# A change to a kernel

A Trainium2 kernel in raw Bass. Each change is traced through the code before it is run; then its result is given, and at the end why.

## The inputs

From the reference program:

~~~python
kernel_name = 'mk_flamingo_gated_d4_seqx_r8_dc3a0c'
~~~

The reference program's inputs, by name, type and shape:

~~~text
x: float32 [8, 128, 128]
ctx_1024: float32 [8, 128, 128]
_lenS2: int32 [8]
mask_BxSxS2_bf0: bool [8, 128, 128]
mask_BxSxS2_ik0: int32 [8, 128, 128]
g_xattn: float32 [4]
g_ffn: float32 [4]
L0_xattn_Wq: float32 [16, 64, 128]
L0_xattn_Wk: float32 [16, 64, 128]
L0_xattn_Wv: float32 [16, 64, 128]
L0_xattn_Wo: float32 [128, 1024]
L0_ffn_w_gate: float32 [512, 128]
L0_ffn_w_up: float32 [512, 128]
L0_ffn_w_down: float32 [128, 512]
L1_xattn_w_q: float32 [128, 128]
L1_xattn_w_k: float32 [128, 128]
L1_xattn_w_v: float32 [128, 128]
L1_xattn_w_o: float32 [128, 128]
L1_xattn_b_o: float32 [128]
L1_ffn_Wg: float32 [128, 8]
L1_ffn_W1: float32 [8, 128, 512]
L1_ffn_b1: float32 [8, 512]
L1_ffn_W2: float32 [8, 512, 128]
L1_ffn_b2: float32 [8, 128]
L2_xattn_W: float32 [128, 128]
L2_xattn_b: float32 [128]
L2_ffn_W_fc: float32 [512, 128]
L2_ffn_ln_w: float32 [512]
L2_ffn_ln_b: float32 [512]
L2_ffn_W_proj: float32 [128, 512]
L3_xattn_w_q: float32 [128, 128]
L3_xattn_b_q: float32 [128]
L3_xattn_w_k: float32 [128, 128]
L3_xattn_b_k: float32 [128]
L3_xattn_w_v: float32 [128, 128]
L3_xattn_b_v: float32 [128]
L3_xattn_w_o: float32 [128, 128]
L3_xattn_b_o: float32 [128]
L3_ffn_norm1_w: float32 [128]
L3_ffn_w1: float32 [512, 128]
L3_ffn_act_scale: float32 [1]
L3_ffn_act_bias: float32 [1]
L3_ffn_norm2_w: float32 [512]
L3_ffn_w2: float32 [128, 512]
~~~

## The kernel

This version passes the check below. Parts that the changes do not touch are left out, as marked.

~~~python
from contextlib import ExitStack
import concourse.bass as bass
from concourse import mybir
F32 = mybir.dt.float32
BF16 = mybir.dt.bfloat16
I32 = mybir.dt.int32
U8 = mybir.dt.uint8
U32 = mybir.dt.uint32
ALU = mybir.AluOpType
ACT = mybir.ActivationFunctionType
AX = mybir.AxisListType
P = 128
B = 8
N = B * P
H = 16
DK0 = 64
DK = P // H
GH = 4
G = H // GH
VW = DK + 1
VW0 = DK0 + 1
F = 512
FT = F // P
NE = 8
# ... lines 25 to 27 left out
SP_ = -(-CAP // SC)
SLOT = SC * SP_
# ... lines 30 to 35 left out
PACK_FIRST = dict(ctxT=N, wkT_1=P, wkT_3=P, wvT_13=2 * P, ident=P, ones=P, causal=P, hmask=GH, bk_3=1, bq_3=1, gates=8, x=N)
PACK_ATT0 = dict(wkT_0=H * DK0, wqT_0=H * DK0, wvT_0=H * DK0, woT_0=H * DK0)
PACK_REST = dict(kiota=P, utri=P, eiota=NE, piota=1, act_sb=2, lnw_2=FT, wg=NE, lnb_2=FT,
                 wqT_1=P, woT_1=P, wqT_3=P, woT_3=P, woT_2=P, bo_1=P, bo_2=P, bo_3=P)
PACK_FFN = dict(gateT=F, upT=F, downT=F, fcT=F, projT=F, w1T=F, w2T=F, nw1=P, nw2=F)
PACK_CTX = dict(ctx=N, b2T=NE)
PACKS = [PACK_FIRST, PACK_ATT0, PACK_REST, PACK_FFN, PACK_CTX]
# ... lines 43 to 48 stand in the diff
    def back(self, n):
        return Item(self.b - n, self.rep - n) if self.rep - n >= 0 else None
class Event:
    def __init__(self, sem, per, base):
        self.sem, self.per, self.base = sem, per, base
    def at(self, item, j=None):
        return self.per * item.b + (self.base + (self.per if j is None else j))
def steps_of(offsets):
    last = max(at + B + LAG[n] for n, at in offsets.items())
# ... lines 58 to 66 left out
def walk(eng, plan, stages, before={}, after={}, run=lambda layer, fn, it, *args: fn(it, *args)):
    def stage(layer, s, loop, lag, fn, *args):
        rep = s - lag
# ... lines 70 to 75 left out
    def slot(layer, s, entries, loop=None):
# ... lines 77 to 82 left out
    def single(layer, s, loop=None):
# ... lines 84 to 95 left out
        elif what[1] in stages:
# ... lines 97 to 105 left out
EXPERT_BUFS = 5
A0, F0, A1, ROUTE, MOE, A2, F2, A3, F3 = range(9)
LAG = [3, 2, 3, 1, 3, 3, 3, 3, 3]
KIND = ["att", "ffn", "att", "route", "moe", "att_2", "ffn_2", "att", "ffn"]
SIDE = [0, 1, 0, 1, None, 2, 3, 0, 1]
# ... lines 111 to 113 left out
def build(nc, packs, rows_d, mask0_d, mask1_d, lens_d, experts_d, xrows_d, yrows_d, out_d):
    with ExitStack() as ctx:
        def sb(name, shape, dt=F32):
            return ctx.enter_context(nc.sbuf_tensor(name, shape, dt))
# ... lines 118 to 128 left out
        col = {}
        packed = []
        for n, pack in enumerate(PACKS):
            tile = sb(f"pack{n}", [P, sum(pack.values())])
            packed.append(tile)
            at = 0
# ... lines 135 to 140 left out
        ident = col["ident"]
# ... lines 142 to 147 left out
        mask1_i32 = sb("mask1_i32", [P, B, P], I32)
        lens_i = sb("lens_i", [P, B], I32)
        lens_f = sb("lens_f", [P, B])
        qneg = sb("qneg", [P, B])
        neg0 = sb("neg0", [P, B, P], BF16)
# ... lines 153 to 160 stand in the diff
        stats_h = sb("stats_h", [P, 2, STATS])
        mv_h = sb("mv_h", [P, 2, 2])
        rstd = [sb(f"rstd{n}", [P, 2, 4]) for n in range(2)]
# ... lines 164 to 169 stand in the diff
        late = va0[:, :, :, :].rearrange("p k h n -> p (k h n)")
        at = 0
        def spare(*shape):
            nonlocal at
            n = 2
# ... lines 175 to 184 left out
            stats.append(spare(STATS))
            mv.append(spare(2))
            rstd.append(spare(4))
        prob2, probT2, mx2, rden2 = spare(P), spare(P), spare(2), spare(2)
        hid_f2, hT_f2 = qT[:, :, 0:F], qT[:, :, F:2 * F]
# ... lines 190 to 195 stand in the diff
        minus_half = sb("minus_half", [P, 1])[:, 0:1]
        minus_magic = sb("minus_magic", [P, 1])[:, 0:1]
        xm = sb("xm", [P, 2, P])
        xqT = sb("xqT", [P, 2, P], BF16)
        qs = sb("qs", [P, 2, 8])
# ... lines 201 to 212 left out
        xn_all = sb("xn_all", [P, B, P])
# ... lines 214 to 232 left out
        bank = [ctx.enter_context(nc.psum_tensor(f"bank{i}", [P, 512], F32)) for i in range(8)]
        S_BANK, T_BANK, O_BANK, R_BANK = (0, 1), (2, 3), (4, 5), (6, 7)
# ... lines 235 to 251 left out
        cleared = sem("cleared")
# ... lines 253 to 261 left out
        E = {
# ... lines 263 to 267 left out
            A2: events(A2, sum=2, ln=3, rs=2, xt=1, xt_sb=1, scores=1, shift=2, probs=1, probsT=1, probsT_sb=1, pv=1,
                       norm=2, ot=1, ot_sb=1, y=1, resid=1),
# ... lines 270 to 273 left out
        emptied = {
# ... lines 275 to 281 left out
            (F3, "xt"): ("xt_sb", 1), (F3, "up"): ("relu", 1), (F3, "ht"): ("ht_sb", 1), (F3, "y"): ("resid", 1),
            (F2, "xt"): ("xt_sb", 1), (F2, "up"): ("gelu", 1), (F2, "ht"): ("ht_sb", 1), (F2, "y"): ("resid", 1),
            (ROUTE, "xt"): ("xt_sb", 1), (ROUTE, "lg"): ("lg", 2), (ROUTE, "places"): ("row", 1),
            (MOE, "xt"): ("xt_sb", 1), (MOE, "y"): ("yt_sb", 1), (MOE, "yb"): ("y_sb", 2),
        }
        for a in (A0, A1, A3):
            for g in range(G):
# ... lines 289 to 294 stand in the diff
            emptied[a, "ot"] = ("ot_sb", 1)
            emptied[a, "y"] = ("resid", 1)
        for t in range(FT):
            emptied[MOE, f"h{t}"] = ("gelu", t + 1)
        def wait(eng, layer, name, item, j=None):
            if item is not None:
                ev = E[layer][name]
                eng.wait_ge(ev.sem, ev.at(item, j))
# ... lines 303 to 311 left out
        def _(sp):
# ... lines 313 to 356 left out
            for b in range(B):
                wait(sp, F3, "resid", Item(b, b))
                sp.dma_start(out_d[:, P * b:P * b + P], x_sb[:, b, :]).then_inc(stored, 16)
            sp.wait_ge(stored, 16 * B)
        @block.gpsimd
        def _(pool):
# ... lines 363 to 370 stand in the diff
            pool.tensor_copy(identb[:, :], ident).then_inc(pool_const, 1)
            pool.tensor_copy(onesb[:, :], ones).then_inc(pool_const, 1)
            def masks():
                pool.wait_ge(loaded[2], 16)
                pool.tensor_copy(utrib[:, :], col["utri"]).then_inc(pool_const, 1)
                pool.wait_ge(mask1_loaded, 16)
                pool.tensor_scalar(neg1[:, :, :], mask1_i32[:, :, :], 0.0, NEG, ALU.is_equal, ALU.mult).then_inc(pool_const, 1)
# ... lines 378 to 380 left out
                pool.tensor_scalar(qneg[:, :], lens_f[:, :], col["piota"], NEG, ALU.is_le, ALU.mult).then_inc(pool_const, 1)
                pool.wait_ge(pool_const, 7)
                for b in range(B):
                    pool.tensor_scalar(neg2[:, b, :], col["kiota"], lens_f[:, b:b + 1], qneg[:, b:b + 1], ALU.is_ge,
                                       ALU.mult).then_inc(pool_const, 1)
            def inverse_root(it, layer, name, out, src, scale, eps):
                ev = E[layer][name]
                pool.tensor_scalar(out, src, scale, eps, ALU.mult, ALU.add).then_inc(ev.sem, 1)
                pool.wait_ge(ev.sem, ev.at(it, 1))
                pool.tensor_tensor(out, out, minus_half, ALU.pow).then_inc(ev.sem, 1)
            def rs(it, layer):
                wait(pool, layer, "ln", it, 2)
# ... lines 393 to 396 left out
            def rms(it, src, j, v, n, name):
                wait(pool, F3, src, it, j)
                inverse_root(it, F3, name, v[:, it.k, 4:5], v[:, it.k, 0:1], 1.0 / n, 1e-8)
            def weigh(it):
                wait(pool, F3, "biased", it)
                wait(pool, F3, "ht", it.back(2))
                pool.tensor_tensor(hid2[:, it.k, :], hid[:, it.k, :], col["nw2"], ALU.mult).then_inc(E[F3]["hw"].sem, 1)
            def mask_keys(it, layer, kT):
                if it.rep == 0:
                    pool.wait_ge(kv_act, 2 if layer == A1 else 6)
# ... lines 407 to 411 left out
                wait(pool, layer, "scores", it.back(n))
                pool.tensor_tensor(k4[layer][:, it.b % n, :].rearrange("p (h t) -> p h t", h=GH),
                                   kT[:, bass.ds(it.b, 1), :].to_broadcast([P, GH, P]),
                                   col["hmask"].rearrange("p (h a) -> p h a", a=1).to_broadcast([P, GH, P]),
                                   ALU.mult).then_inc(E[layer]["k4"].sem, 1)
            def scatter(it):
# ... lines 418 to 420 left out
                for j in range(TOPK):
                    pool.indirect_dma_start(xrows_d, bass.IndirectOffsetOnAxis(ap=row_of[:, it.b, j:j + 1], axis=0),
                                            xn_all[:, it.b, :], None).then_inc(scattered, 16)
# ... lines 424 to 451 left out
        def _(act):
            def evac(dst, src, layer, name, **kw):
                act.activation(dst, src, ACT.Identity if kw else ACT.Copy, **kw).then_inc(E[layer][name].sem, 1)
            def xt_sb(it, layer):
                wait(act, layer, "xt", it)
                evac(xnT[SIDE[layer]][:, it.k, :], bank[bank_of_xt(layer)][:, 0:P], layer, "xt_sb")
            def exps(it, layer, g):
# ... lines 459 to 470 stand in the diff
            def q_sb(it, layer):
# ... lines 472 to 482 stand in the diff
                act.activation(prob2[:, it.k, :], bank[S_BANK[1]][:, 0:P], ACT.Exp, bias=mx2[:, it.k, 1:2],
                               scale=float(P) ** -0.5, accum_out=rden2[:, it.k, 1:2]).then_inc(E[A2]["probs"].sem, 1)
            def probsT_sb2(it):
                wait(act, A2, "probsT", it)
                evac(probT2[:, it.k, :], bank[O_BANK[it.k]][:, 0:P], A2, "probsT_sb")
# ... lines 488 to 490 left out
            def hq_sb(it, layer):
                wait(act, layer, "ht", it)
# ... lines 493 to 500 left out
            def up_sb(it):
                wait(act, F0, "up", it)
                wait(act, F0, "ht", it.back(2))
# ... lines 504 to 512 left out
            def hid3(it):
# ... lines 514 to 516 left out
                act.activation(hid[:, k, :], sg[:, k, :], ACT.Identity, bias=col["act_sb"][:, 1:2],
                               scale=col["act_sb"][:, 0:1]).then_inc(E[F3]["biased"].sem, 1)
# ... lines 519 to 525 left out
            def hT_sb2(it):
                wait(act, F2, "ht", it)
                evac(hT_f2[:, it.k, :], bank[bank_of_ht[F2]][:, :], F2, "ht_sb")
            def gelu_e(it):
                wait(act, MOE, "y", it.back(2))
                for t in range(FT):
                    wait(act, MOE, "h", it, t + 1)
                    act.activation(hT[:, it.k, t, :], bank[t][:, 0:SLOT], ACT.Gelu_apprx_tanh,
                                   bias=expert[it.b % EXPERT_BUFS][:, F + t:F + t + 1]).then_inc(E[MOE]["gelu"].sem, 1)
            def yt_sb(it):
                if it.rep == 0:
                    act.wait_ge(loaded[4], 16)
                wait(act, MOE, "yb", it.back(2))
                wait(act, MOE, "y", it)
                evac(yT[:, it.k, :], bank[O_BANK[it.k]][:, 0:SLOT], MOE, "yt_sb", bias=col["b2T"][:, it.b:it.b + 1])
            def kv_sb(n, c):
                kT, va = ((kT_1, va_1), (kT_3, va_3))[n]
                kw = dict(bias=col["bk_3"]) if n else {}
                half = slice(4 * (c % 2), 4 * (c % 2) + 4)
                act.wait_ge(kv_pe, 4 * n + c + 1)
                if c < 2:
# ... lines 547 to 553 stand in the diff
                    kv_sb(1, c)
            def prepare():
                act.wait_ge(loaded[0], 16)
                act.activation(tanh_g[:, :], col["gates"], ACT.Tanh).then_inc(gates_ready, 1)
                for c in range(4):
                    kv_sb(0, c)
            def route_exp():
                act.wait_ge(route_dve, 1)
                act.activation(w_tok[:, :, :], w_tok[:, :, :], ACT.Exp).then_inc(route_act, 1)
                kv3_sb()
            def attention(layer):
                return [
                    [(2, exps, layer, 3), (2, probsT_sb, layer, 2)],
                    [(3, ot_sb, layer), (1, exps, layer, 0), (2, probsT_sb, layer, 3)],
                    [(1, exps, layer, 1), (1, probsT_sb, layer, 0), (0, xt_sb, layer)],
                    [(1, exps, layer, 2), (1, probsT_sb, layer, 1), (0, q_sb, layer)]]
            stages = {
                A0: [[(2, exps, A0, 3), (2, probsT_sb, A0, 2), (0, k_sb, 0)],
                     [(1, exps, A0, 0), (2, probsT_sb, A0, 3), (0, k_sb, 1)],
# ... lines 573 to 582 stand in the diff
                F2: [[None, None], [], [(1, gelu2), None, None], [(0, xt_sb, F2), (2, hT_sb2)]],
                A3: [[(2, exps, A3, 3), None, (2, probsT_sb, A3, 2)],
                     [(3, ot_sb, A3), None, (1, exps, A3, 0), (2, probsT_sb, A3, 3), None],
                     [None, (1, exps, A3, 1), (1, probsT_sb, A3, 0), (0, xt_sb, A3), (1, probsT_sb, A3, 1)],
                     [(1, exps, A3, 2), (0, q_sb, A3)]],
# ... lines 588 to 594 stand in the diff
        def _(pe):
            def before_in_bank(layer, piece, b):
                mine = bank_of(layer, piece, b)
                here = order.index((layer, piece, b))
                return next((p for p in reversed(order[:here]) if bank_of(*p) == mine), None)
            def claim(it, layer, piece):
                found = before_in_bank(layer, piece, it.rep)
                if found is None:
                    return
                pl, pp, pb = found
                name, j = emptied[pl, pp]
                if pl != layer:
                    wait(pe, pl, name, Item(pb, pb), j)
                    if isinstance(it.b, int):
                        return
                    pl, pp, pb = before_in_bank(layer, piece, it.rep + 2)
                    pb -= 2
                    name, j = emptied[pl, pp]
                    assert pl == layer and E[layer][name].at(Item(pb, pb), j) > 0
                wait(pe, layer, name, Item(it.b + (pb - it.rep), pb), j)
# ... lines 615 to 633 left out
            def xt(it, layer):
                wait(pe, layer, "ln" if layer not in (F0, F3) else "quant", it)
                claim(it, layer, "xt")
                src = xn_all[:, it.b, :] if layer == ROUTE else (xm if layer in (F0, F3) else xn[SIDE[layer]])[:, it.k, :]
                pe.transpose(bank[bank_of_xt(layer)][:, 0:P], src, ident).then_inc(E[layer]["xt"].sem, 1)
            def row_scores0(it, c):
                for a in range(2):
# ... lines 641 to 644 left out
                    pe.matmul(bank[S_BANK[a]][:, :].rearrange("p (h t) -> p h t", h=GH), identb[:, :],
                              neg0[:, bass.ds(it.b, 1), :].to_broadcast([P, GH, P]), start=True, stop=False)
                wait(pe, A0, "q_sb", it, 1 + c)
                wait(pe, A0, "k_sb", it, 1 + c)
                for t in range(4):
# ... lines 650 to 656 stand in the diff
            def scores(it, layer, g):
                claim(it, layer, f"s{g}")
                out = bank[S_BANK[g % 2]]
                neg = {A1: neg1, A3: None}[layer]
                if neg is not None:
                    if g == 0 and it.rep == 0:
# ... lines 663 to 665 left out
                wait(pe, layer, "q_sb", it, g + 1)
                wait(pe, layer, "k4", it)
                mm_ = pe.matmul(out[:, :], qz[:, it.k, P * g:P * g + P], k4[layer][:, it.b % K4_BUFS[layer], :],
                                start=neg is None, stop=True)
                mm_.then_inc(E[layer]["scores"].sem, 1)
            def probsT(it, layer, g):
                wait(pe, layer, "probs", it, g + 1)
                claim(it, layer, f"t{g}")
                for j in range(GH):
                    mm_ = pe.transpose(bank[T_BANK[g % 2]][:, P * j:P * j + P], prob[:, g % 2, P * j:P * j + P], ident)
                mm_.then_inc(E[layer]["probsT"].sem, 1)
            def pv(it, layer, g):
                wait(pe, layer, "probsT_sb", it, g + 1)
                if layer == A0:
                    wait(pe, A0, "v_sb", it, 1 + g // 2)
                    claim(it, layer, f"pv{g}")
                elif g == 0:
                    claim(it, layer, "pv0")
                for j in range(GH):
                    h = GH * g + j
                    if layer == A0:
# ... lines 687 to 696 stand in the diff
                if it.rep == 0 and c == 0:
                    pe.wait_ge(att0_loaded["kqv".index(which)], 16)
                if which == "q" and c == 0:
                    wait(pe, A0, "xt_sb", it)
                claim(it, A0, piece)
                out = bank[bank_of(A0, piece, it.rep)]
                if which == "v":
                    mm_ = pe.matmul(out[:, :], ctxT[:, it.b, :], col["wvT_0"][:, 512 * c:512 * c + 512], start=True, stop=True)
                else:
                    w = col["wkT_0" if which == "k" else "wqT_0"]
                    for t in range(4):
                        rhs = ctxT[:, bass.ds(it.b, 1), :] if which == "k" else xnT[0][:, it.k:it.k + 1, :]
                        mm_ = pe.matmul(out[:, P * t:P * t + P].rearrange("p (a n) -> p a n", a=1),
                                        w[:, 512 * c + P * t:512 * c + P * t + P], rhs, start=True, stop=True)
                mm_.then_inc(E[A0][which + "ps"].sem, 1)
            def ot0(it, c):
                wait(pe, A0, "norm", it, 4 * c + 4)
# ... lines 714 to 716 left out
                for t in range(4):
                    mm_ = pe.transpose(out[:, P * t:P * t + P], o_n[:, it.k, 512 * c + P * t:512 * c + P * t + P], ident)
                mm_.then_inc(E[A0]["ot"].sem, 1)
            def y0(it):
                if it.rep == 0:
                    pe.wait_ge(att0_loaded[3], 16)
                wait(pe, A0, "ot_sb", it)
                claim(it, A0, "y")
                out = bank[R_BANK[1]][:, 0:P]
                for t in range(8):
                    mm_ = pe.matmul(out, oT[:, it.k, P * t:P * t + P], col["woT_0"][:, P * t:P * t + P],
                                    start=(t == 0), stop=(t == 7))
                mm_.then_inc(E[A0]["y"].sem, 1)
            def q(it, layer):
                wait(pe, layer, "xt_sb", it)
# ... lines 732 to 737 stand in the diff
                pe.transpose(bank[R_BANK[0]][:, 0:P], o_n[:, it.k, mine_of(layer)], ident).then_inc(E[layer]["ot"].sem, 1)
            def y(it, layer):
                n = {A1: 1, A2: 2, A3: 3}[layer]
# ... lines 741 to 747 stand in the diff
                claim(it, A2, "s")
                if it.rep == 0:
                    pe.wait_ge(pool_const, 7 + B)
                out = bank[S_BANK[1]][:, 0:P].rearrange("p (a n) -> p a n", a=1)
                pe.matmul(out, identb[:, :], neg2[:, bass.ds(it.b, 1), :], start=True, stop=False)
                pe.matmul(out, xnT[SIDE[A2]][:, it.k, :], ctxT[:, bass.ds(it.b, 1), :], start=False, stop=True
                          ).then_inc(E[A2]["scores"].sem, 1)
            def probsT2(it):
                wait(pe, A2, "probs", it)
                claim(it, A2, "t")
                pe.transpose(bank[O_BANK[it.k]][:, 0:P], prob2[:, it.k, :], ident).then_inc(E[A2]["probsT"].sem, 1)
            def pv2(it):
                wait(pe, A2, "probsT_sb", it)
                claim(it, A2, "pv")
                pe.matmul(bank[O_BANK[it.k]][:, 0:P].rearrange("p (a n) -> p a n", a=1), probT2[:, it.k, :],
                          ctx_tok[:, bass.ds(it.b, 1), :], start=True, stop=True).then_inc(E[A2]["pv"].sem, 1)
            def up(it, layer, piece, w, lhs):
                wait(pe, layer, "xt_sb", it)
# ... lines 766 to 768 left out
            def ht(it, layer):
                src = hid2 if layer != F2 else hid_f2
# ... lines 771 to 775 left out
                for t in range(FT):
                    mm_ = pe.transpose(bank[bank_of_ht[layer]][:, P * t:P * t + P], src[:, it.k, P * t:P * t + P], ident)
                mm_.then_inc(E[layer]["ht"].sem, 1)
            def y_ffn(it, layer, w):
# ... lines 780 to 784 left out
                src = hT_f2 if layer == F2 else hqT
                for t in range(FT):
                    mm_ = pe.matmul(out, src[:, it.k, P * t:P * t + P], w[:, P * t:P * t + P],
                                    start=(t == 0 and layer != F2), stop=(t == FT - 1))
                mm_.then_inc(E[layer]["y"].sem, 1)
            def logits(it):
                wait(pe, ROUTE, "xt_sb", it)
# ... lines 792 to 794 left out
            def xt_e(it):
                pe.wait_ge(x_loaded[it.b], 16)
                claim(it, MOE, "xt")
                for c in range(SC):
                    mm_ = pe.transpose(bank[R_BANK[0]][:, SP_ * c:SP_ * c + SP_], x_in[0:SP_, it.b, P * c:P * c + P],
                                       ident[0:SP_, 0:SP_])
                mm_.then_inc(E[MOE]["xt"].sem, 1)
            def hidden(it, piece):
# ... lines 803 to 806 left out
                if t == 0:
                    pe.wait_ge(expert_loaded[it.b], 16)
                    wait(pe, MOE, "xt_sb", it)
                pe.matmul(bank[t][:, 0:SLOT], expert[it.b % EXPERT_BUFS][:, P * t:P * t + P], xeT[:, it.k, :],
                          start=True, stop=True).then_inc(E[MOE]["h"].sem, 1)
            def down(it):
                claim(it, MOE, "y")
                w = expert[it.b % EXPERT_BUFS]
                for t in range(FT):
                    wait(pe, MOE, "gelu", it, t + 1)
                    mm_ = pe.matmul(bank[O_BANK[it.k]][:, 0:SLOT], w[:, F + FT + P * t:F + FT + P * t + P], hT[:, it.k, t, :],
                                    start=(t == 0), stop=(t == FT - 1))
                mm_.then_inc(E[MOE]["y"].sem, 1)
            def y_back(it):
                wait(pe, MOE, "yt_sb", it)
                claim(it, MOE, "yb")
                for c in range(SC):
                    mm_ = pe.transpose(bank[R_BANK[1]][0:SP_, P * c:P * c + P], yT[:, it.k, SP_ * c:SP_ * c + SP_], ident)
                mm_.then_inc(E[MOE]["yb"].sem, 1)
            def kv(n, c):
                first = 4 * (c % 2)
                out = bank[c]
                if c < 2:
                    mm_ = pe.matmul(out[:, :], col["wkT_3" if n else "wkT_1"],
                                    ctxT[:, first:first + 4, :].rearrange("p b t -> p (b t)"), start=True, stop=True)
                else:
                    if n:
                        pe.matmul(out[:, :].rearrange("p (b n) -> p b n", b=4), ones,
                                  crow[:, :].rearrange("p (a n) -> p a n", a=1).to_broadcast([P, 4, P]), start=True, stop=False)
                    for b in range(4):
                        mm_ = pe.matmul(out[:, P * b:P * b + P], ctxT[:, first + b, :], col["wvT_13"][:, P * n:P * n + P],
                                        start=not n, stop=(not n or b == 3))
                mm_.then_inc(kv_pe, 1)
            def kv3():
# ... lines 841 to 847 stand in the diff
                    if c == 3:
                        wait(pe, ROUTE, "lg", last)
                    kv(1, c)
            def prepare():
                pe.wait_ge(loaded[0], 16)
# ... lines 853 to 856 left out
            def weight_sums():
                pe.wait_ge(wsum_dve, len(TERNARY))
                wait(pe, A0, "v_sb", Item(2, 2))
                pe.matmul(bank[R_BANK[0]][:, 0:len(TERNARY)], ones, asum[:, :], start=True, stop=True).then_inc(wsum_pe, 1)
                pe.wait_ge(wsum_dve, len(TERNARY) + 1)
            def places(it):
# ... lines 863 to 867 left out
                pe.matmul(out, onesb[:, :], before_b[:, it.b, :], start=False, stop=True).then_inc(E[ROUTE]["places"].sem, 1)
            def fold():
                pe.wait_ge(tern_dve, 3 * len(TERNARY))
                wait(pe, MOE, "y_sb", Item(NE - 1, NE - 1))
                for t in range(FT):
                    mm_ = pe.matmul(bank[R_BANK[1]][0:1, 0:P], col["lnb_2"][:, t:t + 1], tern["projT"][:, P * t:P * t + P],
                                    start=(t == 0), stop=(t == FT - 1))
                mm_.then_inc(fold_pe, 1)
# ... lines 876 to 881 left out
            stages = {
                A0: [[(1, row_scores0, 0), (2, probsT, A0, 2), (3, ot0, 1), (2, pv, A0, 1), (0, proj0, 'k', 0)],
                     [(2, probsT, A0, 3), (0, proj0, 'k', 1), (3, y0), (2, pv, A0, 2), (0, xt, A0), (2, ot0, 0)],
                     [(1, probsT, A0, 0), (1, row_scores0, 1), (0, proj0, 'v', 0), (0, proj0, 'q', 0), (2, pv, A0, 3)],
                     [(1, probsT, A0, 1), (0, proj0, 'v', 1), (0, proj0, 'q', 1), (1, pv, A0, 0)]],
                F0: [[(2, y_ffn, F0, tern['downT']), (1, up, F0, 'up', tern['upT'][:, :], xqT)],
# ... lines 888 to 896 stand in the diff
                     [],
                     [],
                     []],
                A2: [[(3, ot, A2), (2, probsT2), (1, scores2), None], [], [(2, pv2), None, (3, y, A2)], [(0, xt, A2)]],
                F2: [[None, (3, y_ffn, F2, projw)],
# ... lines 902 to 913 left out
            def piece_name(layer, fn, args):
                if fn is xt:
                    return "xt"
                if fn in (scores, probsT, pv):
                    return {scores: "s", probsT: "t", pv: "pv"}[fn] + str(args[1])
                if fn is proj0:
                    return args[0] + str(args[1])
                if fn is ot0:
                    return f"ot{args[0]}"
                if fn is up:
# ... lines 924 to 930 stand in the diff
                if fn is row_scores0:
                    order.extend((layer, f"s{g}", it.rep) for g in (2 * args[0], 2 * args[0] + 1))
                else:
                    order.append((layer, piece_name(layer, fn, (it, *args)[1:]), it.rep))
            walk(None, PLAN, stages, run=note)
# ... lines 936 to 942 left out
        def _(dve):
            def chain(layer, name, it, start=0):
                ev = E[layer][name]
                count = [start]
                def do(ins, hold=True):
                    ins.then_inc(ev.sem, 1)
                    count[0] += 1
                    yield
                    if hold:
                        dve.wait_ge(ev.sem, ev.at(it, count[0]))
                return do
# ... lines 954 to 957 left out
            def ln_stats(it, layer):
# ... lines 959 to 963 left out
                else:
                    wait(dve, BEFORE[layer], "resid", it)
# ... lines 966 to 969 left out
            def ln(it, layer):
# ... lines 971 to 974 left out
                elif layer in PREVIOUS:
                    last = Item(B - 2 + k, B - 2 + k)
                    wait(dve, PREVIOUS[layer], "xt", last)
# ... lines 978 to 980 left out
                yield from do(dve.tensor_scalar(out, xs(it), mv[z][:, k, 0:1], rstd[z][:, k, 0:1], ALU.subtract, ALU.mult),
                   hold=layer in (F0, F3))
            def resid(it, layer):
# ... lines 984 to 986 left out
                dve.scalar_tensor_tensor(xs(it), out, tanh_g[:, n:n + 1], xs(it), ALU.mult, ALU.add
                                         ).then_inc(E[layer]["resid"].sem, 1)
            def resid_q(it, layer):
                wait(dve, layer, "y", it)
                scale = hs[:, it.k, 7:8]
                out = bank[bank_of_y[layer]][:, 0:P].rearrange("p (a n) -> p a n", a=1)
                dve.scalar_tensor_tensor(xs(it), out, scale, xs(it), ALU.mult, ALU.add).then_inc(E[layer]["resid"].sem, 1)
            def shifted(it, layer, g):
                src = bank[S_BANK[g % 2]][:, :].rearrange("p (h t) -> p h t", h=GH)
                m = mx[:, g % 2, :]
                wait(dve, layer, "scores", it, 2 * (g // 2) + 2 if layer == A0 else g + 1)
                do = chain(layer, "shifted", it, 2 * g)
                yield from do(dve.tensor_reduce(m, src, AX.X, ALU.max))
                if g >= 2 or it.rep >= 1:
                    wait(dve, layer, "probsT", it, g - 1)
# ... lines 1002 to 1007 stand in the diff
                dve.tensor_copy(va0[:, it.k, 8 * c:8 * c + 8, 0:DK0], bank[R_BANK[0]][:, :].rearrange(
                    "p (h n) -> p h n", h=8)).then_inc(E[A0]["v_sb"].sem, 1)
            def ot_sb0(it, c):
                wait(dve, A0, "ot", it, c + 1)
                if c == 0:
                    wait(dve, A0, "y", it.back(2))
                dve.tensor_copy(oT[:, it.k, 512 * c:512 * c + 512], bank[R_BANK[1]][:, :]).then_inc(E[A0]["ot_sb"].sem, 1)
            def norm0(it, g):
                src = bank[O_BANK[g % 2]][:, 0:GH * VW0].rearrange("p (h n) -> p h n", h=GH)
                wait(dve, A0, "pv", it, g + 1)
# ... lines 1018 to 1020 left out
                if g == 0:
                    wait(dve, A0, "ot", it.back(2))
                half = o_n[:, it.k, 512 * (g // 2):512 * (g // 2) + 512].rearrange("p (h a n) -> p h a n", h=GH, a=2)
                yield from do(dve.tensor_tensor(half[:, :, g % 2, :], src[:, :, 0:DK0], r.to_broadcast([P, GH, DK0]), ALU.mult), hold=False)
            def norm(it, layer):
                src = bank[O_BANK[it.k]][:, 0:H * VW].rearrange("p (h n) -> p h n", h=H)
                wait(dve, layer, "pv", it)
# ... lines 1028 to 1030 left out
                wait(dve, layer, "ot", it.back(2))
                yield from do(dve.tensor_tensor(o_n[:, it.k, 0:P].rearrange("p (h n) -> p h n", h=H), src[:, :, 0:DK],
                                     r.to_broadcast([P, H, DK]), ALU.mult), hold=False)
            def shift2(it):
                wait(dve, A2, "scores", it)
                wait(dve, A2, "probs", it.back(2))
# ... lines 1037 to 1039 left out
            def norm2(it):
                wait(dve, A2, "pv", it)
                wait(dve, A2, "probs", it)
                do = chain(A2, "norm", it)
                yield from do(dve.reciprocal(rden2[:, it.k, 0:1], rden2[:, it.k, 1:2]))
                wait(dve, A2, "ot", it.back(2))
                yield from do(dve.tensor_scalar(o_n[:, it.k, P:2 * P], bank[O_BANK[it.k]][:, 0:P], rden2[:, it.k, 0:1], None, ALU.mult),
                   hold=False)
# ... lines 1048 to 1106 left out
            def hid2_ln(it):
# ... lines 1108 to 1110 left out
                yield from do(dve.tensor_scalar(hid_f2[:, k, :], hid_f2[:, k, :], mv_h[:, k, 0:1], rstd[SIDE[F2]][:, k, 1:2], ALU.subtract, ALU.mult),
                   hold=False)
            def choose(it):
# ... lines 1114 to 1116 left out
                src = bank[T_BANK[1]][:, 0:NE]
# ... lines 1118 to 1125 left out
                                      ).then_inc(E[ROUTE]["before"].sem, 1)
# ... lines 1127 to 1129 left out
                                      ).then_inc(E[ROUTE]["before"].sem, 1)
            def row_numbers(it):
                wait(dve, ROUTE, "places", it)
# ... lines 1133 to 1148 left out
            def xeT_sb(it):
                wait(dve, MOE, "xt", it)
                wait(dve, MOE, "h", it.back(2))
                dve.tensor_copy(xeT[:, it.k, :], bank[R_BANK[0]][:, 0:SLOT]).then_inc(E[MOE]["xt_sb"].sem, 1)
            def y_sb(it):
                wait(dve, MOE, "yb", it)
                if it.b >= 2:
                    dve.wait_ge(y_stored[it.k], 16 * (it.b // 2))
                for rows, part in ((SP_, slice(0, P * (SC - 1))), (CAP - SP_ * (SC - 1), slice(P * (SC - 1), P * SC))):
                    dve.tensor_copy(y_out[0:rows, it.k, part], bank[R_BANK[1]][0:rows, part]).then_inc(E[MOE]["y_sb"].sem, 1)
# ... lines 1159 to 1167 left out
            class Count:
                def __init__(self, s):
                    self.s, self.n = s, 0
                def do(self, ins, hold=True):
                    ins.then_inc(self.s, 1)
                    self.n += 1
                    if hold:
                        dve.wait_ge(self.s, self.n)
            rt = Count(route_dve)
            sums, ternary = Count(wsum_dve), Count(tern_dve)
            def weights(it):
                for n in {1: range(0, 4), 2: range(4, 7)}.get(it.rep, ()):
                    dve.wait_ge(loaded[3], 16)
                    sums.do(dve.tensor_reduce(asum[:, n:n + 1], col[TERNARY[n]], AX.X, ALU.add, apply_absolute_value=True),
                            hold=False)
# ... lines 1183 to 1202 left out
            def fold():
# ... lines 1204 to 1210 left out
                fd.do(dve.tensor_copy(crow[0:1, :], bank[R_BANK[1]][0:1, 0:P]), hold=False)
            def prepare():
                dve.memset(minus_magic, -MAGIC).then_inc(prep_dve, 1)
                dve.memset(crow[:, :], 0.0).then_inc(crow_clear, 1)
                dve.wait_ge(loaded[0], 16)
                dve.wait_ge(mask0_loaded, 16)
# ... lines 1217 to 1223 stand in the diff
                    [[(1, shifted, layer, 0), (0, ln_stats, layer)]],
                    [[(1, shifted, layer, 1), (0, ln, layer)], (3, resid, layer)],
                    [(1, shifted, layer, 2)],
                    [[(1, shifted, layer, 3), (2, norm, layer)]]]
            stages = {
                A0: [[[(1, shifted, A0, 0), (0, ln_stats, A0)], (2, norm0, 1), (3, ot_sb0, 1)],
                     [[(1, shifted, A0, 1), (0, ln, A0), (0, weights)], (3, resid, A0), (2, norm0, 2), (2, ot_sb0, 0)],
# ... lines 1231 to 1240 stand in the diff
                F2: [[(0, ln_stats, F2)],
                     [None, None, (3, resid, F2), None, (0, ln, F2)],
                     [(2, hid2_ln)],
                     [(1, hid2_stats), None, None, None, None]],
                A3: [[None, (2, shifted, A3, 3), (0, ln_stats, A3)],
                     [(1, shifted, A3, 0), (0, ln, A3), (1, shifted, A3, 1), None],
# ... lines 1247 to 1259 left out
def kernel(**inputs):
# ... lines 1261 to 1276 left out
    cols = dict(
# ... lines 1278 to 1280 left out
        ident=np.eye(P, dtype=f), ones=np.ones((P, P), f),
        hmask=(part[:, None] % (GH * DK) // DK == np.arange(GH)[None]).astype(f),
        bk_3=a["L3_xattn_b_k"], bq_3=a["L3_xattn_b_q"],
        gates=everywhere(np.concatenate([a["g_xattn"], a["g_ffn"]])),
        wkT_0=heads_T(a["L0_xattn_Wk"]), wqT_0=heads_T(a["L0_xattn_Wq"]), wvT_0=heads_T(a["L0_xattn_Wv"]),
        woT_0=tiles(a["L0_xattn_Wo"].T),
        causal=np.where(part[None] > part[:, None], f(NEG), f(0)), kiota=everywhere(part.astype(f)),
        utri=(part[:, None] < part[None]).astype(f),
# ... lines 1289 to 1295 stand in the diff
        fcT=a["L2_ffn_W_fc"].T, projT=tiles(a["L2_ffn_W_proj"].T), w1T=a["L3_ffn_w1"].T, w2T=tiles(a["L3_ffn_w2"].T),
        nw1=everywhere(a["L3_ffn_norm1_w"]), nw2=everywhere(a["L3_ffn_norm2_w"]),
    )
    arrays = {f"pack{n}_d": pack(cols, p) for n, p in enumerate(PACKS)}
    row = dict(bv_3=a["L3_xattn_b_v"])
    arrays["rows_d"] = np.concatenate([row[n] for n in ROWS]).reshape(1, -1)
# ... lines 1302 to 1316 left out
~~~

## The check

Each version is built for the chip and then run in the instruction-level simulator with its race detector on. The run must end, and the outputs must be finite and agree with the reference within bounds. A version can fail by a data race, a semaphore race, a deadlock, NaN or inf, wrong values, a read of memory that it has not written, or a refusal by the build. The simulator fills memory that was never written with NaN and refuses most reads of bytes that still belong to an earlier tile. The race detector takes semaphore waits and drains, with what follows from them, as order. Queue order serves between TensorE's matmuls and transposes, except in the row-tile case below; on another engine it does not order a compute instruction's write after an earlier compute instruction's read, whatever the distance. It also counts as data races, when nothing orders them, two engines on one PSUM bank and 32-partition quadrant, reads included; two matmuls from different row tiles of one tiling mode into one bank and quadrant; and two Pool instructions in which different Q7 cores both read or both write the same 16 partitions, the cores being counted from each operand's start partition. A wait on an engine's compute instruction covers its earlier compute instructions. Most reads of SBUF or PSUM bytes last written under another tensor's name are refused, padding included.

## Change 1, to the kernel above

~~~diff
--- before.py
+++ after.py
@@ -43,6 +43,7 @@
 ROWS = dict(bv_3=P)
 EXPERT = F + FT + F
 TERNARY = ["gateT", "upT", "downT", "fcT", "projT", "w1T", "w2T"]
+VSTEP = 32
 class Item:
     def __init__(self, b, rep):
         self.b, self.rep, self.k = b, rep, rep % 2
@@ -153,8 +154,8 @@
         neg1 = sb("neg1", [P, B, P], BF16)
         neg2 = sb("neg2", [P, B, P], BF16)
         kT_1 = sb("kT_1", [P, B, P])
-        kT_3 = sb("kT_3", [P, B, P])
-        va_1 = sb("va_1", [P, B, H, VW])
+        hi_1 = sb("hi_1", [P, B // 2 * H * VSTEP])
+        kT_3 = hi_1[:, 0:N].rearrange("p (b t) -> p b t", b=B)
         va_3 = sb("va_3", [P, B, H, VW])
         stats = [sb(f"stats{n}", [P, 2, STATS]) for n in range(2)]
         mv = [sb(f"mv{n}", [P, 2, 2]) for n in range(2)]
@@ -164,6 +165,8 @@
         xn = [sb(f"xn{n}", [P, 2, P]) for n in range(2)]
         xnT = [sb(f"xnT{n}", [P, 2, P]) for n in range(2)]
         kz = sb("kz", [P, 2, 2 * H * DK0])
+        kz0 = kz[:, 0, :].rearrange("p (k n) -> p k n", k=2)
+        va_1 = [v.rearrange("p (b h n) -> p b h n", b=B // 2, h=H) for v in (kz[:, 1, :], hi_1[:, :])]
         qz = sb("qz", [P, 2, F])
         qT = sb("qT", [P, 2, H * DK0])
         va0 = sb("va0", [P, 2, H, VW0])
@@ -190,6 +193,7 @@
         prob = sb("prob", [P, 2, F])
         probT = sb("probT", [P, 2, F])
         mx = sb("mx", [P, 2, GH])
+        mxn = sb("mxn", [P, 2, GH])
         rden = sb("rden", [P, 2, H])
         o_n = sb("o_n", [P, 2, H * DK0])
         oT = sb("oT", [P, 2, H * DK0])
@@ -289,6 +293,8 @@
                 emptied[a, f"s{g}"] = ("shifted", 2 * g + 2)
                 emptied[a, f"t{g}"] = ("probsT_sb", g + 1)
                 emptied[a, f"pv{g}"] = ("norm", 2 * g + 2 if a == A0 else 2)
+        for g in range(G):
+            emptied[A1, f"s{g}"] = ("probs", g + 1)
         for a in (A1, A3):
             emptied[a, "xt"] = ("xt_sb", 1)
             emptied[a, "q"] = ("q_sb", G)
@@ -363,8 +369,9 @@
             pool.memset(minus_half, -0.5).then_inc(pool_const, 1)
             for k in range(2):
                 pool.memset(va0[:, k, :, DK0:VW0], 1.0).then_inc(cleared, 1)
-            for va in (va_1, va_3):
-                pool.memset(va[:, :, :, DK:VW], 1.0).then_inc(cleared, 1)
+            pool.memset(kz[:, 1, :], 0.0).then_inc(cleared, 1)
+            pool.memset(hi_1[:, :], 0.0).then_inc(cleared, 1)
+            pool.memset(va_3[:, :, :, DK:VW], 1.0).then_inc(cleared, 1)
             pool.memset(qz[:, :, :], 0.0).then_inc(cleared, 1)
             pool.memset(moe_rows[:, :], 0.0).then_inc(rows_clear, 1)
             pool.wait_ge(loaded[0], 16)
@@ -459,12 +466,21 @@
                 wait(act, layer, "shifted", it, 2 * g + 2)
                 act.activation(prob[:, g % 2, :], prob[:, g % 2, :], ACT.Exp,
                                scale=float(DK0 if layer == A0 else DK) ** -0.5).then_inc(E[layer]["probs"].sem, 1)
+            def exps1(it, g):
+                wait(act, A1, "shifted", it, 2 * g + 2)
+                if g >= 2 or it.rep >= 1:
+                    wait(act, A1, "probsT", it, g - 1)
+                for j in range(GH):
+                    ins = act.activation(prob[:, g % 2, P * j:P * j + P], bank[S_BANK[g % 2]][:, P * j:P * j + P], ACT.Exp,
+                                         bias=mxn[:, g % 2, j:j + 1],
+                                         accum_out=rden[:, it.k, G * j + g:G * j + g + 1])
+                ins.then_inc(E[A1]["probs"].sem, 1)
             def probsT_sb(it, layer, g):
                 wait(act, layer, "probsT", it, g + 1)
                 evac(probT[:, g % 2, :], bank[T_BANK[g % 2]][:, :], layer, "probsT_sb")
             def k_sb(it, c):
                 wait(act, A0, "kps", it, c + 1)
-                evac(kz[:, it.k, 512 * c:512 * c + 512], bank[R_BANK[0]][:, :], A0, "k_sb")
+                evac(kz0[:, it.k, 512 * c:512 * c + 512], bank[R_BANK[0]][:, :], A0, "k_sb")
             def q_sb0(it, c):
                 wait(act, A0, "qps", it, c + 1)
                 evac(qT[:, it.k, 512 * c:512 * c + 512], bank[R_BANK[1]][:, :], A0, "q_sb")
@@ -472,11 +488,14 @@
                 wait(act, layer, "q", it)
                 for g in range(G):
                     mine = slice(GH * DK * g, GH * DK * g + GH * DK)
-                    kw = dict(bias=col["bq_3"][mine]) if layer == A3 else {}
+                    kw = dict(bias=col["bq_3"][mine]) if layer == A3 else dict(scale=float(DK) ** -0.5)
                     evac(qz[mine, it.k, P * g:P * g + P], bank[R_BANK[1]][mine, 0:P], layer, "q_sb", **kw)
             def ot_sb(it, layer):
                 wait(act, layer, "ot", it)
                 evac(oT[:, it.k, mine_of(layer)], bank[R_BANK[0]][:, 0:P], layer, "ot_sb")
+            def rt_sb(it):
+                wait(act, A1, "ot", it)
+                evac(xn_all[:, it.b, :], bank[R_BANK[0]][:, 0:P], A1, "ot_sb")
             def exps2(it):
                 wait(act, A2, "scores", it)
                 wait(act, A2, "shift", it)
@@ -547,7 +566,8 @@
                     act.activation(kT[:, half, :].rearrange("p b t -> p (b t)"), bank[c][:, :],
                                    ACT.Identity if kw else ACT.Copy, **kw).then_inc(kv_act, 1)
                 else:
-                    act.activation(va[:, half, :, 0:DK], bank[c][:, :].rearrange("p (b h n) -> p b h n", b=4, h=H),
+                    dst = va[:, half, :, 0:DK] if n else va[c % 2][:, :, :, 0:DK]
+                    act.activation(dst, bank[c][:, :].rearrange("p (b h n) -> p b h n", b=4, h=H),
                                    ACT.Copy).then_inc(kv_act, 1)
             def kv3_sb():
                 for c in range(4):
@@ -573,10 +593,10 @@
                      [(0, xt_sb, A0), (1, exps, A0, 1), (1, probsT_sb, A0, 0), (0, q_sb0, 0)],
                      [(1, exps, A0, 2), (1, probsT_sb, A0, 1), (0, q_sb0, 1)]],
                 F0: [[(1, up_sb)], [], [None, None, (0, xq_sb, F0), (1, hq_sb, F0)], [None, (0, half_gate)]],
-                A1: [[(2, exps, A1, 3), (2, probsT_sb, A1, 2)],
-                     [(3, ot_sb, A1), (1, exps, A1, 0), (2, probsT_sb, A1, 3)],
-                     [(1, exps, A1, 1), (1, probsT_sb, A1, 0), (0, xt_sb, A1)],
-                     [(1, exps, A1, 2), (1, probsT_sb, A1, 1), (0, q_sb, A1)]],
+                A1: [[(2, exps1, 3), (2, probsT_sb, A1, 2)],
+                     [(1, exps1, 0), (2, probsT_sb, A1, 3)],
+                     [(1, exps1, 1), (1, probsT_sb, A1, 0), (0, xt_sb, A1), None, (2, rt_sb)],
+                     [(1, exps1, 2), (1, probsT_sb, A1, 1), (0, q_sb, A1)]],
                 ROUTE: [[], [], [(0, xt_sb, ROUTE)], []],
                 MOE: [[(1, gelu_e), (2, yt_sb)], [], [], []],
                 A2: [[None, None], [None, None, (1, xt_sb, A2), (2, probsT_sb2)], [(3, ot_sb, A2), (1, exps2)], []],
@@ -588,7 +608,7 @@
                 F3: [[None, None, (1, relu3)], [None, (1, hid3), (2, hq_sb, F3)], [], [None, (0, xq_sb, F3)]],
             }
             act.wait_ge(prep_dve, 1)
-            act.wait_ge(cleared, 5)
+            act.wait_ge(cleared, 6)
             prepare()
             walk(act, PLAN, stages, before={(MOE, 0): route_exp})
         @block.tensor
@@ -650,7 +670,7 @@
                     cols = slice(512 * c + P * t, 512 * c + P * t + P)
                     for a in range(2):
                         rows = slice(64 * a, 64 * a + 64)
-                        mm_ = pe.matmul(bank[S_BANK[a]][:, P * t:P * t + P], qT[rows, it.k, cols], kz[rows, it.k, cols],
+                        mm_ = pe.matmul(bank[S_BANK[a]][:, P * t:P * t + P], qT[rows, it.k, cols], kz0[rows, it.k, cols],
                                         start=False, stop=(t == 3))
                         if t == 3:
                             mm_.then_inc(E[A0]["scores"].sem, 1)
@@ -687,10 +707,14 @@
                         h = 8 * (g // 2) + 2 * j + g % 2
                         mm_ = pe.matmul(bank[O_BANK[g % 2]][:, VW0 * j:VW0 * j + VW0], probT[:, g % 2, P * j:P * j + P],
                                         va0[:, it.k, h, :], start=True, stop=True)
+                    elif layer == A1:
+                        at = VSTEP * (H * (it.b % (B // 2)) + h) - DK * g
+                        mine = (kz[:, 1, :], hi_1[:, :])[it.b // (B // 2)]
+                        mm_ = pe.matmul(bank[O_BANK[it.k]][VSTEP * j:VSTEP * j + VSTEP, 0:P], mine[:, at:at + VSTEP],
+                                        probT[:, g % 2, P * j:P * j + P], start=(g == 0), stop=(g == G - 1))
                     else:
-                        va = va_1 if layer == A1 else va_3
                         mm_ = pe.matmul(bank[O_BANK[it.k]][:, VW * h:VW * h + VW], probT[:, g % 2, P * j:P * j + P],
-                                        va[:, bass.ds(it.b, 1), h, :], start=True, stop=True)
+                                        va_3[:, bass.ds(it.b, 1), h, :], start=True, stop=True)
                 mm_.then_inc(E[layer]["pv"].sem, 1)
             def proj0(it, which, c):
                 piece = f"{which}{c}"
@@ -732,6 +756,10 @@
                 claim(it, layer, "q")
                 pe.matmul(bank[R_BANK[1]][:, 0:P], col["wqT_1" if layer == A1 else "wqT_3"], xnT[0][:, it.k, :],
                           start=True, stop=True).then_inc(E[layer]["q"].sem, 1)
+            def rt(it):
+                wait(pe, A1, "norm", it, 1)
+                claim(it, A1, "ot")
+                pe.transpose(bank[R_BANK[0]][:, 0:P], xn_all[:, it.b, :], ident).then_inc(E[A1]["ot"].sem, 1)
             def ot(it, layer):
                 wait(pe, layer, "norm", it)
                 claim(it, layer, "ot")
@@ -741,7 +769,7 @@
                 claim(it, layer, "y")
                 out = bank[R_BANK[1]][:, 0:P]
                 pe.matmul(out, ones, col[f"bo_{n}"], start=True, stop=False)
-                wait(pe, layer, "ot_sb", it)
+                wait(pe, layer, "norm" if layer == A1 else "ot_sb", it)
                 pe.matmul(out, oT[:, it.k, mine_of(layer)], col[f"woT_{n}"], start=False, stop=True).then_inc(E[layer]["y"].sem, 1)
             def scores2(it):
                 wait(pe, A2, "xt_sb", it)
@@ -841,7 +869,7 @@
                 last = Item(B - 1, B - 1)
                 for c in range(4):
                     if c < 2:
-                        wait(pe, A1, "shifted", last)
+                        wait(pe, A1, "probs", last)
                     else:
                         wait(pe, A1, "probsT_sb", last)
                         pe.wait_ge(rows_loaded, 16)
@@ -888,9 +916,9 @@
                      [],
                      [None, None, (0, xt, F0), (1, ht, F0)],
                      [None, (0, up, F0, 'gate', tern['gateT'][:, :], xqT)]],
-                A1: [[(1, scores, A1, 0), (2, probsT, A1, 2), (2, pv, A1, 1), (3, ot, A1)],
+                A1: [[(1, scores, A1, 0), (2, probsT, A1, 2), (2, pv, A1, 1)],
                      [(1, scores, A1, 1), (2, probsT, A1, 3), (2, pv, A1, 2), (3, y, A1)],
-                     [(1, scores, A1, 2), (1, probsT, A1, 0), (2, pv, A1, 3), (0, xt, A1)],
+                     [(1, scores, A1, 2), (1, probsT, A1, 0), (2, pv, A1, 3), (0, xt, A1), (2, rt)],
                      [(1, scores, A1, 3), (1, probsT, A1, 1), (0, q, A1), (1, pv, A1, 0)]],
                 ROUTE: [[(1, logits)], [None, None, None, None, (1, places)], [(0, xt, ROUTE)], []],
                 MOE: [[(0, xt_e), (1, hidden, 'h0'), (1, hidden, 'h1'), (3, y_back), (1, hidden, 'h2'), (1, hidden, 'h3'), (2, down)],
@@ -924,7 +952,7 @@
                     return args[1]
                 if fn is hidden:
                     return args[0]
-                return {xt_e: "xt", down: "y", y_back: "yb", places: "places", y0: "y", q: "q", ot: "ot", y: "y", scores2: "s", probsT2: "t", pv2: "pv", ht: "ht",
+                return {xt_e: "xt", down: "y", y_back: "yb", places: "places", y0: "y", q: "q", ot: "ot", rt: "ot", y: "y", scores2: "s", probsT2: "t", pv2: "pv", ht: "ht",
                         y_ffn: "y", logits: "lg"}[fn]
             order = []
             def note(layer, fn, it, *args):
@@ -1002,6 +1030,23 @@
                 yield from do(dve.tensor_tensor(prob[:, g % 2, :].rearrange("p (h t) -> p h t", h=GH), src,
                                      m.rearrange("p (h a) -> p h a", a=1).to_broadcast([P, GH, P]), ALU.subtract),
                    hold=False)
+            def shifted1(it, g):
+                wait(dve, A1, "scores", it, g + 1)
+                do = chain(A1, "shifted", it, 2 * g)
+                src = bank[S_BANK[g % 2]][:, :].rearrange("p (h t) -> p h t", h=GH)
+                yield from do(dve.tensor_reduce(mx[:, g % 2, :], src, AX.X, ALU.max))
+                if g >= 2 or it.rep >= 1:
+                    wait(dve, A1, "probs", it, g - 1)
+                yield from do(dve.tensor_scalar(mxn[:, g % 2, :], mx[:, g % 2, :], -1.0, None, ALU.mult), hold=False)
+            def norm1(it):
+                wait(dve, A1, "probs", it)
+                dve.reciprocal(xn_all[:, it.b, :].rearrange("p (h n) -> p h n", h=H), rden[:, it.k, :].rearrange(
+                    "p (h a) -> p h a", a=1).to_broadcast([P, H, DK])).then_inc(E[A1]["norm"].sem, 1)
+            def scale1(it):
+                wait(dve, A1, "ot_sb", it)
+                wait(dve, A1, "pv", it)
+                dve.tensor_tensor(oT[:, it.k, 0:P], bank[O_BANK[it.k]][:, 0:P], xn_all[:, it.b, :], ALU.mult
+                                  ).then_inc(E[A1]["norm"].sem, 1)
             def v_sb(it, c):
                 wait(dve, A0, "vps", it, c + 1)
                 wait(dve, A0, "pv", it.back(2), 2 * c + 2)
@@ -1217,7 +1262,7 @@
                 dve.scalar_tensor_tensor(neg0[:, :, :], mask0_u8[:, :, :], NEG,
                                          col["causal"].rearrange("p (a t) -> p a t", a=1).to_broadcast([P, B, P]),
                                          ALU.mult, ALU.min).then_inc(prep_dve, 1)
-                dve.wait_ge(cleared, 5)
+                dve.wait_ge(cleared, 6)
                 dve.wait_ge(gates_ready, 1)
             def attention(layer):
                 return [
@@ -1231,10 +1276,10 @@
                      [(1, shifted, A0, 2), (0, v_sb, 0), (2, norm0, 3)],
                      [(1, shifted, A0, 3), (0, v_sb, 1), (1, norm0, 0)]],
                 F0: [[(2, resid_q, F0), (0, ln_stats, F0)], [[(1, hid0), (0, ln_quant, F0)]], [], []],
-                A1: [[[(1, shifted, A1, 0), (0, ln_stats, A1)]],
-                     [[(1, shifted, A1, 1), (0, ln, A1)], (3, resid, A1)],
-                     [(1, shifted, A1, 2)],
-                     [[(1, shifted, A1, 3), (2, norm, A1)]]],
+                A1: [[[(1, shifted1, 0), (0, ln_stats, A1)], (2, norm1)],
+                     [[(1, shifted1, 1), (0, ln, A1)], (3, resid, A1)],
+                     [(1, shifted1, 2)],
+                     [(1, shifted1, 3), (2, scale1)]],
                 ROUTE: [[(0, ln_stats, ROUTE), (1, choose)], [(0, ln, ROUTE), (1, row_numbers)], [], []],
                 MOE: [[(0, xeT_sb), (3, y_sb)], [], [], []],
                 A2: [[(0, sum_stats)], [], [(1, shift2), (2, norm2), (0, ln, A2)], [(3, resid, A2), None, None, None, None]],
@@ -1289,7 +1334,7 @@
         b2T=a["L1_ffn_b2"].T, eiota=everywhere(np.arange(NE, dtype=f)), piota=part.astype(f),
         act_sb=everywhere(np.concatenate([a["L3_ffn_act_scale"], a["L3_ffn_act_bias"]])),
         lnw_2=a["L2_ffn_ln_w"].reshape(FT, P).T, lnb_2=a["L2_ffn_ln_b"].reshape(FT, P).T, wg=a["L1_ffn_Wg"],
-        wqT_1=a["L1_xattn_w_q"].T, woT_1=a["L1_xattn_w_o"].T, wqT_3=a["L3_xattn_w_q"].T, woT_3=a["L3_xattn_w_o"].T,
+        wqT_1=a["L1_xattn_w_q"].T, woT_1=a["L1_xattn_w_o"].T.reshape(G, GH, DK, P).swapaxes(0, 1).reshape(P, P), wqT_3=a["L3_xattn_w_q"].T, woT_3=a["L3_xattn_w_o"].T,
         woT_2=a["L2_xattn_W"].T,
         bo_1=top_row(a["L1_xattn_b_o"]), bo_2=top_row(a["L2_xattn_b"]), bo_3=top_row(a["L3_xattn_b_o"]),
         gateT=a["L0_ffn_w_gate"].T, upT=a["L0_ffn_w_up"].T, downT=tiles(a["L0_ffn_w_down"].T),
~~~

### Trace

**1. Hunks in order.**
- `VSTEP = 32` is new.
- `kT_3` becomes a view of columns 0:1024 of the new `hi_1` [P,2048]. `va_1` becomes two views, `kz[:, 1, :]` and `hi_1`. `kz0` is `kz[:, 0, :]` as [P,2,1024]. `mxn` [P,2,4] is new.
- `emptied[A1, s{g}]` is now `("probs", g + 1)`.
- Pool memsets: two for `va0`, then `kz[:,1]`, `hi_1`, `va_3`, `qz`. The `cleared` waits go from 5 to 6.
- ACT: `exps1`, `k_sb` into `kz0`, scale in A1 `q_sb`, `rt_sb`, `kv_sb` destination, A1 stages.
- PE: `row_scores0` reads `kz0`; A1 `pv` writes 32-partition strips of `O_BANK`; `rt` replaces `ot`; `y` waits `norm`; `kv3` waits `probs`; `piece_name` gets `rt`.
- DVE: `shifted1`, `norm1`, `scale1`, stages.
- `woT_1` rows are permuted.

**2. Space and clears.** Removed per partition: `kT_3` 4096 B and `va_1` 8·16·9·4 = 4608 B. Added: `hi_1` 8192 B and `mxn` 32 B. The total falls by 480 B. The increments to `cleared` are 2+1+1+1+1 = 6, matching both waits.

**3. Does the V window pick only one head?** `at = 32*(16*(b%4)+h) - 8*g`, with h = 4g+j.
- g=0, j=0, b=0: at=0, V at columns 0..7, then zeros.
- b=0, g=3, j=0: h=12, at=360. Columns 360..383 are offsets 8..31 of head 11, all zero. V of head 12 is at 384..391, window offset 24.
- b=7, g=3, j=3: at = 32·63−24 = 1992, end 2024, inside 2048.

`kv_sb` writes only `0:DK` of each 32, and ACT first waits `cleared` 6, so the padding is Pool's zeros. PE reaches these bytes through `wait(pe, layer, "probsT_sb", it, g + 1)`, an ACT signal later than ACT's waits and copies. The names match: `kz` and `hi_1` throughout.

**4. Accumulation across g.** Output is `[32*j:32*j+32, 0:P]`, K=128, M=32, columns 0..127 of one bank. `start=(g == 0)` clears only quadrant j, and four j values cover four quadrants. Later g add everywhere, with zeros outside strip 8g..8g+7. Could the next item's start clear these bits? Item i+1 uses the other `O_BANK`, and item i+2 claims `pv0` on `norm` 2, the `scale1` increment. Start partitions 0/32/64/96 are legal column tiles, and all four use one row tile.

**5. Layout agreement.** Row of head 4g+j, dim d is 32j+8g+d. `rden` column is `G*j+g`, so the broadcast by 8 in `norm1` puts 1/sum at column 32j+8g+d, and `rt` moves that onto the partition. `woT_1` as (g,j,d) swapped to (j,g,d) gives the same row.

The score scale moves onto q, and `exps1` uses scale 1 with bias −max. The mask is no longer scaled down, so masked entries are only more negative. A fully masked row has NEG in both score and maximum, so it cancels.

**6. Counts.** `shifted1` increments twice per g, as `shifted` did. `exps1` attaches one increment to the last of four activations, and a wait on it covers the earlier three. `norm1` plus `scale1` give the two `norm` increments of the old chain, in queue order norm1(i), scale1(i), norm1(i+1). `rt` gives one `ot`, `rt_sb` one `ot_sb`. The A1 event table is left out, but these totals equal the old ones.

**7. Is `mx`/`mxn` reuse ordered?** The reduce of g writes `mx[g%2]`, last read by the tensor_scalar of g−2, which has `hold=False`. Between them stands the held reduce of g−1, and its wait covers the earlier instruction. `mxn[g%2]` is rewritten after `wait(dve, A1, "probs", it, g - 1)`, so exps1(g−2) is complete. For g=0, rep=1 the count is item 0's third, which is g=2: correct.

**8. `prob` and `rden`.** exps1(g) overwrites `prob[g%2]` after `probsT` count g−1, which includes g−2. At A1 item 0 the order comes through `shifted`, which waited for an A1 score issued on PE behind the older transposes of that buffer. PLAN itself is left out. `rden[:,k]` is rewritten by exps1(i,0), which waits on shifted1(i,0), queued on DVE after norm1(i−2). That closes it.

**9. S banks.** PE rewrites a score bank after ACT's `probs`, and ACT reads only after DVE's second `shifted`. DVE and ACT are therefore never together on one bank.

**10. Does the steady step deadlock?** In step s:
- ACT slot 0 exps1(s−2,3) needs shifted of the previous step and probsT count 2, issued on PE in slots 2 and 3 of step s−1.
- PE slot 1 scores claims probs 4 of s−2: slot 0 of ACT. PE slot 2 scores(s−1,2) claims exps1(s−1,0), ACT slot 1. PE slot 3 claims exps1(s−1,1), first in ACT slot 2.
- norm1(s−2) in DVE slot 0 needs ACT slot 0. rt(s−2) in PE slot 2 follows xt(s); its possible bank predecessor is drained by `xt_sb`, placed before `rt_sb`. `rt_sb`, last in its slot, also comes behind F0's `hq_sb`.
- scale1 in DVE slot 3 needs `rt_sb` and pv g=3, both slot 2. y(s−3) in slot 1 needs last step's scale1.

No cycle appears.

**11. `xn_all` and `oT`.** norm1 writes `xn_all[:,b]`, PE reads it, ACT overwrites after `ot`, DVE reads after `ot_sb`. ROUTE's `ln` on the same b follows A1 `resid`, which follows y, which waited on scale1. `oT[:,k]` is rewritten by scale1(i) after pv(i), issued on PE at step i+2 behind y(i−2) of step i+1. `scale1` has one PSUM and one SBUF input: legal.

**12. `kT_3` over `hi_1`.** ACT writes it after `kv_pe`, incremented by kv(1,c). kv(1,3) waits for ROUTE's last `lg`, which depends on A1's last resid. kv(1,0) sits in the same helper; its call is left out, but this places it behind all A1 `pv` reads unless unrelated PE work separates them. For banks 0/1 `probs` of item 7 is now the last reader, and the wait was changed accordingly.

**13. Unseen risks.** The old `kz` was twice as wide as A0 needed, so another view such as `k4` may lie in it; those lines are left out. `(…)[it.b // (B // 2)]` needs a Python integer for A1. The printed lines show neither a conflict nor a runtime index.

**14. Weighing.** No printed line yields a fault. The riskiest access is the accumulated strip output in `O_BANK`, closed by `claim(it, layer, "pv0")` with `("norm", 2)` and the quadrant-local `start`. The remaining doubt is a hidden alias in `kz`. The forecast is a pass.

Verdict before the run: it passes the check (chance of passing: 80 in 100).

### Result

The version passed the check. It also gave the right result on a Trainium2 chip.

## Why change 1 passed

A near version produced NaN or inf:

~~~text
NonfiniteError: dt.float32@bank0_set:[[512, 128], [1, 128]]_acted has 16384 nonfinite elements, 100%
~~~

From that version to this one:

~~~diff
--- before.py
+++ after.py
@@ -473,5 +473,5 @@
                 for j in range(GH):
                     ins = act.activation(prob[:, g % 2, P * j:P * j + P], bank[S_BANK[g % 2]][:, P * j:P * j + P], ACT.Exp,
-                                         bias=mxn[:, g % 2, j:j + 1], scale=float(DK) ** -0.5,
+                                         bias=mxn[:, g % 2, j:j + 1],
                                          accum_out=rden[:, it.k, G * j + g:G * j + g + 1])
                 ins.then_inc(E[A1]["probs"].sem, 1)
@@ -489,5 +489,5 @@
                 for g in range(G):
                     mine = slice(GH * DK * g, GH * DK * g + GH * DK)
-                    kw = dict(bias=col["bq_3"][mine]) if layer == A3 else {}
+                    kw = dict(bias=col["bq_3"][mine]) if layer == A3 else dict(scale=float(DK) ** -0.5)
                     evac(qz[mine, it.k, P * g:P * g + P], bank[R_BANK[1]][mine, 0:P], layer, "q_sb", **kw)
             def ot_sb(it, layer):
@@ -596,5 +596,5 @@
                 A1: [[(2, exps1, 3), (2, probsT_sb, A1, 2)],
                      [(1, exps1, 0), (2, probsT_sb, A1, 3)],
-                     [(1, exps1, 1), (2, rt_sb), (1, probsT_sb, A1, 0), (0, xt_sb, A1)],
+                     [(1, exps1, 1), (1, probsT_sb, A1, 0), (0, xt_sb, A1), None, (2, rt_sb)],
                      [(1, exps1, 2), (1, probsT_sb, A1, 1), (0, q_sb, A1)]],
                 ROUTE: [[], [], [(0, xt_sb, ROUTE)], []],
@@ -919,5 +919,5 @@
                 A1: [[(1, scores, A1, 0), (2, probsT, A1, 2), (2, pv, A1, 1)],
                      [(1, scores, A1, 1), (2, probsT, A1, 3), (2, pv, A1, 2), (3, y, A1)],
-                     [(1, scores, A1, 2), (1, probsT, A1, 0), (2, rt), (2, pv, A1, 3), (0, xt, A1)],
+                     [(1, scores, A1, 2), (1, probsT, A1, 0), (2, pv, A1, 3), (0, xt, A1), (2, rt)],
                      [(1, scores, A1, 3), (1, probsT, A1, 1), (0, q, A1), (1, pv, A1, 0)]],
                 ROUTE: [[(1, logits)], [None, None, None, None, (1, places)], [(0, xt, ROUTE)], []],
@@ -1038,5 +1038,5 @@
                 if g >= 2 or it.rep >= 1:
                     wait(dve, A1, "probs", it, g - 1)
-                yield from do(dve.tensor_scalar(mxn[:, g % 2, :], mx[:, g % 2, :], -float(DK) ** -0.5, None, ALU.mult), hold=False)
+                yield from do(dve.tensor_scalar(mxn[:, g % 2, :], mx[:, g % 2, :], -1.0, None, ALU.mult), hold=False)
             def norm1(it):
                 wait(dve, A1, "probs", it)
~~~

The easiest place to break is a fully masked row in `exps1`. The mask matmul puts `NEG` into the score, so scores and row maximum are huge and equal. In this version `mxn` is `mx` times `-1.0`, an exact negation, and ACT adds it with no `scale`. The difference is exactly 0 and the exponential is 1. The softmax scale sits on q instead, in `dict(scale=float(DK) ** -0.5)`, so it never touches the mask.

The near version used `scale=float(DK) ** -0.5` in ACT and `-float(DK) ** -0.5` on DVE. DVE stores a rounded product. ACT, by the ScalarE page, computes `fma(x, scale, bias)` with a single rounding. The two need not cancel: a rounding residue proportional to `NEG` remains, and a positive one overflows Exp if `NEG` is large enough.

The message fits: `bank0` is `S_BANK[0]`, and 128 by 128 is one head's block, 16384 elements. Likely the item is wholly masked, so one residue hits every element, hence 100%. The value of `NEG` and the mask data are not printed. Moving `rt` and `rt_sb` changes order, not values, and likely plays no part. The deciding rule comes from the ScalarE page and the code; the message names only the failing operand.

The trace in hindsight. The forecast was right. Step 5 decided it: "A fully masked row has NEG in both score and maximum, so it cancels." It holds because the factor is exactly -1 and ACT has scale 1, which the step states only in part.

Step 12 holds where it says of the wait in kv(1,3) "this places it behind all A1 `pv` reads", though a later piece's wait does not by itself order kv(1,0): it shows that all A1 `pv` are issued ahead of the helper, since otherwise PE would stand at that wait for ever. `kT_3` covers columns 0:1024 of `hi_1`, which only items 4 and 5 read (512 columns each). Their `pv` work ends on PE by step 7, before scores(7,3) in step 8, whose `probs` kv(1,0) awaits.

Steps 8, 10, 12 and 13 lean on left-out lines. The pass settles the doubts over a hidden alias in `kz` and a runtime index.

To carry over. When a masked softmax is folded into an ACT Exp with a separately computed bias, check that a fully masked row cancels exactly: a scale applied once in a fused multiply-add and once in a rounded product can leave a residue of the mask constant.
